# A change to a kernel

A Trainium2 kernel in raw Bass. Each change is traced through the code before it is run; then its result is given, and at the end why.

## The inputs

From the reference program:

~~~python
kernel_name = 'mk_lm_tower_d1_tok_ids2048_r4_0e961c'
~~~

The reference program's inputs, by name, type and shape:

~~~text
x: int32 [2, 1024]
L0_tok_emb_table: float32 [128, 512]
L0_tok_norm_weight: float32 [512]
L0_tok_proj_weight: float32 [512, 512]
L0_attn_wq: float32 [512, 512]
L0_attn_wk: float32 [512, 128]
L0_attn_wv: float32 [512, 128]
L0_attn_wo: float32 [512, 512]
L0_ffn_w_gate: float32 [2048, 512]
L0_ffn_w_up: float32 [2048, 512]
L0_ffn_w_down: float32 [512, 2048]
~~~

## The kernel

This version passes the check below. Parts that the changes do not touch are left out, as marked.

~~~python
import concourse.bass as bass
from concourse import mybir
from contextlib import ExitStack
ALU = mybir.AluOpType
ACT = mybir.ActivationFunctionType
AX = mybir.AxisListType
F32 = mybir.dt.float32
F16 = mybir.dt.float16
BF16 = mybir.dt.bfloat16
I32 = mybir.dt.int32
ABSMAX = bass.bass_isa.ReduceOp.max
P = 128
B, SEQ, VOCAB, D = 2, 1024, 128, 512
HEADS, KV, HD = 32, 8, 16
HID = 2048
TOK = B * SEQ
DC = D // P
HC = HID // P
TILES = TOK // P
BLK = 256
TPB = BLK // P
BLOCKS = TOK // BLK
REP = HEADS // KV
GT = KV
GB = GT * TPB
GW = REP * VOCAB
PVW = 2 * HD + 1
SLOTS = HC + 4 * TPB
H0_SLOT, Y_SLOT, YT_SLOT, WO_SLOT, DEV_SLOT, NORM_SLOT, XN_SLOT = (9, 18), (11, 19), (13, 20), (14, 21), (15, 22), (16, 22), (17, 23)
PIECES = [(w, c, p) for w in range(3) for p in ("scale", "split") for c in range(4)]
RING = 3
EPS_RMS, EPS_LN = 1e-6, 1e-5
NEG = -3.0e38
X_UP = 2.0 ** 11
C_UP = 32.0
TINY = 1e-30
U_MAX, U_RED, U_SPLIT, D_BOUND, D_RED = [0, 1, 2, 3], 4, [5, 6, 7, 8], [9, 10, 11, 12], 14
RSQRT_MAGIC = float(0x5F3759DF - (1 << 22) - (1 << 31))
NEWTON = 3
LN_STEPS = 3 + 2 + 2 * NEWTON
def lm_block(nc, x_row, x_col, emb, nw, projT, wq, wk, wv, wo, wgT, wuT, wdT, out):
    ctx = ExitStack()
    with ctx:
        def sb(name, width, dt):
            return ctx.enter_context(nc.sbuf_tensor(name, [P, width], dt))
        def sem(name):
            return ctx.enter_context(nc.semaphore(name))
# ... lines 48 to 57 left out
        Wo = sb("wo_split", 2 * DC * D, F16)
# ... lines 59 to 61 left out
        Va3 = Va[:, :].rearrange("p (g c) -> p g c", g=KV)
        OT = sb("onehot_T", TOK, F16)
        Cn = sb("counts", TILES * VOCAB, F16)
        Pen = sb("unseen_penalty", TILES * VOCAB, BF16)
        xT = sb("xn_T_split", 2 * DC * BLK, F16)
        xTh, xTl = (xT[:, i * DC * BLK:(i + 1) * DC * BLK].rearrange("p (c n) -> p c n", c=DC) for i in (0, 1))
        T = [sb(f"weights{i}", GW, F32) for i in range(4)]
# ... lines 69 to 76 left out
        xn = sb("xn", D, F32)
        th = [sb(f"tanh{i}", BLK, F32) for i in range(2)]
        ffn = sb("ffn_results", 2 * D + 4 * BLK, F32)
# ... lines 80 to 84 left out
        ident = sb("ident", P, F32)
        st = sb("ln_stats", 16, F32)
        sc = sb("scales", 48, F32)
        pm = sb("part_max", 40, F32)
        u32 = Us[:, :].bitcast(F32)
        d32 = Ds[:, :].bitcast(F32)
        t_KE = u32[:, 0:4096].rearrange("p (m h v) -> p m h v", m=4, h=8)
        t_proj = u32[:, 4096:6144].rearrange("p (k n) -> p k n", k=DC)
        t_wq = u32[:, 6144:8192].rearrange("p (k n) -> p k n", k=DC)
        t_wo = d32[:, 0:2048]
        t_abs = PVs[0][:, 0:1024].bitcast(F16)
        t_emb, t_en, t_sq, t_h0, t_xt = (d32[:, 2048 + 512 * i:2560 + 512 * i] for i in range(5))
        t_eT = d32[:, 4608:5120].rearrange("p (k u) -> p k u", k=DC)
        t_xtT = d32[:, 5120:5632].rearrange("p (k u) -> p k u", k=DC)
        t_qT = d32[:, 5632:6144].rearrange("p (k u) -> p k u", k=DC)
        t_wk = d32[:, 6144:6656].rearrange("p (k n) -> p k n", k=DC)
        t_wv = d32[:, 6656:7168].rearrange("p (k n) -> p k n", k=DC)
        t_wkr = T[0], T[1], T[2], T[3]
        t_on = Gs[:, 0:2048].bitcast(BF16)
        t_xb = Gs[:, 2048:6144].bitcast(I32)
        g32 = Gs[:, 6144:].bitcast(F32)
        t_iota_r, t_iota_c, t_xc, t_nw, t_mask = (g32[:, 0:128], g32[:, 128:129], g32[:, 132:148],
                                                  g32[:, 148:152], g32[:, 152:160])
        t_xci = g32[:, 160:176].bitcast(I32)
        t_tri, t_ones = (g32[:, 192 + 64 * i:256 + 64 * i].bitcast(BF16) for i in (0, 1))
        stage = [gated[:, 0:4096].bitcast(F32), gated[:, 4096:8192].bitcast(F32), ffn[:, 0:HID]]
        bank = [ctx.enter_context(nc.psum_tensor(f"bank{i}", [P, 512], F32)) for i in range(8)]
        b_S, b_tail, b_WT, b_PV = bank[:4]
        b_ffn = bank[4:]
        x_in, emb_in, proj_in, qkv_in, wo_in = (sem(n) for n in ("x_in", "emb_in", "proj_in", "qkv_in", "wo_in"))
        stage_in = [sem(f"stage{i}_in") for i in range(RING)]
        stage_used = [sem(f"stage{i}_used") for i in range(RING)]
        consts = sem("consts")
        passed = sem("waits_passed")
        cstep = sem("const_step")
        vstep, astep = sem("vector_step"), sem("scalar_step")
        onehot = sem("onehot")
        cnt_up = sem("counts_scaled")
        cnt_mm, cnt_ev = sem("counts_mm"), sem("counts_evacuated")
        tab = {n: sem("tab_" + n) for n in ("ssq1", "en", "eT_mm", "eT", "proj", "ssq2", "h0", "h0hi", "xt", "xtT_mm", "xtT",
                                            "wkr", "q_mm", "k_mm", "v_mm", "q", "ke", "s_mm", "maxes", "reduced",
                                            "vwo", "scaled", "hi", "lo", "vone", "fmax")}
        split_hi, split_lo = ([sem(f"{w}_{half}") for w in ("gate", "up", "down")] for half in ("hi", "lo"))
        red = [sem(f"{w}_reduced") for w in ("gate", "up", "down")]
        bound = [sem(f"{w}_bound") for w in ("gate", "up", "down")]
        scaled = [sem(f"{w}_scaled") for w in ("gate", "up", "down")]
# ... lines 131 to 144 left out
        POW = dict(S=0, V=1, wo=2, g=3, u=4, d=5)
        def pw(n):
            return sc[:, POW[n]:POW[n] + 1]
        def col(i):
            return sc[:, i:i + 1]
        s_S, s_V, s_wo, s_g, s_u, s_d = (col(8 + i) for i in range(6))
        c_exp, c_nexp, c_vo, c_tanh, c_out, c_tmp = (col(16 + i) for i in range(6))
        def grp(ap):
            return ap.rearrange("p (h v) -> p h v", h=REP)
        def piece_src(i):
            w, c, _ = PIECES[i]
            if w < 2:
                return (wgT, wuT)[w][c * P:(c + 1) * P, :]
            return wdT.rearrange("(j p) n -> p j n", p=P)[:, 4 * c:4 * c + 4, :]
        def piece_dst(i, half):
            w, c, _ = PIECES[i]
            at = half * DC * HID + c * HID
            return (Gs, Us, Ds)[w][:, at:at + HID]
        def wait_apart(eng, signal, value):
            eng.wait_ge(signal, value)
            eng.sem_inc(passed, 1)
        def arrived(eng, i):
            eng.wait_ge(stage_in[i % RING], 16 * (i // RING + 1))
        def piece(w, purpose, c):
            return PIECES.index((w, c, purpose))
        block = ctx.enter_context(nc.Block())
        @block.sync
        def _(sp):
            sp.sem_inc(fin_rdy, TPB)
            for k in range(TPB):
                sp.sem_inc(stored[k], 16)
            sp.dma_start(t_xci, x_col).then_inc(x_in, 16)
            sp.dma_start(t_xb, x_row.partition_broadcast(P)).then_inc(x_in, 16)
            sp.dma_start(t_emb, emb).then_inc(emb_in, 16)
            sp.dma_start(t_nw, nw).then_inc(emb_in, 16)
            sp.dma_start(t_proj, projT.rearrange("(k p) n -> p k n", p=P)).then_inc(proj_in, 16)
            sp.dma_start(t_wk, wk.rearrange("(k p) n -> p k n", p=P)).then_inc(qkv_in, 16)
            sp.dma_start(t_wq, wq.rearrange("(k p) n -> p k n", p=P)).then_inc(qkv_in, 16)
            sp.dma_start(t_wv, wv.rearrange("(k p) n -> p k n", p=P)).then_inc(qkv_in, 16)
            sp.dma_start(t_wo.rearrange("p (k n) -> p k n", k=DC),
                         wo.rearrange("(k p) n -> p k n", p=P)).then_inc(wo_in, 16)
            for i, (w, _, _) in enumerate(PIECES):
                if i >= RING:
                    sp.wait_ge(stage_used[i % RING], i // RING)
                dst = stage[i % RING]
                if w == 2:
                    dst = dst.rearrange("p (j n) -> p j n", j=4)
                sp.dma_start(dst, piece_src(i)).then_inc(stage_in[i % RING], 16)
            with sp.Fori(0, BLOCKS) as m:
                for k in range(TPB):
                    sp.wait_ge(fin_rdy, m * TPB + TPB + k + 1)
                    sp.dma_start(out[bass.ds(m * BLK + k * P, P), :], outs[k][:, :]).then_inc(stored[k], 16)
            for k in range(TPB):
                sp.wait_ge(stored[k], 16 * BLOCKS + 16)
        @block.gpsimd
        def _(pool):
# ... lines 201 to 222 left out
                                     .broadcast_to([P, KV, REP, HD]))
            last.then_inc(tab["wkr"], 1)
            pool.wait_ge(tab["maxes"], 1)
            g.partition_all_reduce(pm[:, 16:20], pm[:, 0:4], P, ABSMAX).then_inc(tab["reduced"], 1)
            def reduce_bound(w):
                pool.wait_ge(bound[w], 4 if w == 2 else 1)
                if w == 2:
                    g.partition_all_reduce(pm[:, 24:28], pm[:, 4:8], P, ABSMAX).then_inc(red[w], 1)
                else:
                    g.partition_all_reduce(pm[:, 20:21], pm[:, 12:13], P, ABSMAX).then_inc(red[w], 1)
            def prep(s):
                if s == U_RED:
                    reduce_bound(1)
                if s == D_RED:
                    reduce_bound(2)
            def slots(n, att, ffn, m):
                if ffn:
                    pool.wait_ge(fin_rdy, m * TPB + TPB)
                    wait_apart(pool, h1_rdy, m * TPB + TPB)
                    g.tensor_copy(h1c[0][:, :], h1n[0][:, :])
                    g.tensor_copy(h1c[1][:, :], h1n[1][:, :]).then_inc(h1_cp, 1)
                for s in range(SLOTS):
                    if att and s < GB:
                        k = s // GT
                        wait_apart(pool, exp_done, n * GB + s + 1)
                        w = grp(T[s % 4][:, :])
                        cs = Cn[:, bass.ds(n * BLK + k * P, P)].unsqueeze(1).broadcast_to([P, REP, VOCAB])
                        g.tensor_tensor(w, w, cs, ALU.mult).then_inc(w_rdy, 1)
                    if ffn and 1 <= s <= HC:
                        j = s - 1
                        pool.wait_ge(gt_hi, m * HC + j + 1)
                        g.tensor_tensor(gtl[:, j, :], g2[j % 2][:, :], gth[:, j, :], ALU.subtract).then_inc(gt_lo, 1)
                    for k in range(TPB):
                        if att and s == Y_SLOT[k]:
                            pool.wait_ge(pv_ev, n * GB + GT * k + GT)
                            if not isinstance(n, int) or n * TPB + k > 0:
                                pool.wait_ge(yt_rdy, n * TPB + k)
                            pv = PVs[k][:, :].rearrange("p (h c) -> p h c", h=HEADS)
                            yv = y[:, :].rearrange("p (h d) -> p h d", h=HEADS)
                            g.tensor_tensor(yv, pv[:, :, 0:HD], pv[:, :, HD:2 * HD], ALU.add).then_inc(num_rdy, 1)
                            pool.wait_ge(num_rdy, n * TPB + k + 1)
                            pool.wait_ge(rd_rdy, n * TPB + k + 1)
                            g.tensor_tensor(yv, yv, rden[k][:, :].unsqueeze(2).broadcast_to([P, HEADS, HD]),
                                            ALU.mult).then_inc(y_rdy, 1)
                    if not ffn:
                        prep(s)
# ... lines 269 to 273 left out
        def _(act):
            a = nc.scalar
            act.wait_ge(emb_in, 32)
            a.activation(t_sq, t_emb, ACT.Square, accum_out=st[:, 0:1]).then_inc(tab["ssq1"], 1)
            for i in range(4):
                act.wait_ge(cnt_mm, i + 1)
                a.activation(Cn[:, i * 512:(i + 1) * 512], bank[i][:, :], ACT.Copy, scale=C_UP).then_inc(cnt_up, 1)
            act.wait_ge(tab["proj"], 1)
            act.wait_ge(tab["ssq1"], 1)
            a.activation(t_sq, bank[5][:, :], ACT.Square, accum_out=st[:, 1:2]).then_inc(tab["ssq2"], 1)
            act.wait_ge(tab["h0"], 1)
            a.activation(H0[:, 0:D], t_h0, ACT.Copy, scale=X_UP).then_inc(tab["h0hi"], 1)
            act.wait_ge(wo_in, 16)
            a.activation(t_abs, t_wo, ACT.Abs,
                         accum_out=pm[:, 2:3]).then_inc(tab["fmax"], 1)
            act.wait_ge(tab["xtT_mm"], 1)
            a.activation(t_xtT.rearrange("p k u -> p (k u)"), bank[4][:, :], ACT.Copy).then_inc(tab["xtT"], 1)
            act.wait_ge(tab["q_mm"], 1)
            a.activation(t_qT.rearrange("p k u -> p (k u)"), bank[6][:, :], ACT.Copy).then_inc(tab["q"], 1)
            act.wait_ge(tab["scaled"], 1)
            for i in range(8):
                a.activation(Sh[:, i * 512:(i + 1) * 512], bank[i][:, :], ACT.Copy, scale=s_S).then_inc(tab["hi"], 1)
            vs = xn[:, 0:P].rearrange("p (g d) -> p g d", g=KV)
            a.activation(Va3[:, :, 0:HD], vs, ACT.Copy, scale=s_V).then_inc(tab["hi"], 1)
            a.activation(Wo[:, 0:DC * D], t_wo, ACT.Copy, scale=s_wo).then_inc(tab["hi"], 1)
            def split_high(w, c):
                i = piece(w, "split", c)
                arrived(act, i)
                if c == 0 and w:
                    act.wait_ge(scaled[w], 1)
                a.activation(piece_dst(i, 0), stage[i % RING], ACT.Copy,
                             scale=(s_g, s_u, s_d)[w]).then_inc(split_hi[w], 1)
            def prep(s):
                if s in U_SPLIT:
                    split_high(1, U_SPLIT.index(s))
                if s in D_BOUND:
                    c = D_BOUND.index(s)
                    i = piece(2, "scale", c)
                    arrived(act, i)
                    a.activation(stage[i % RING], stage[i % RING], ACT.Abs,
                                 accum_out=pm[:, 4 + c:5 + c]).then_inc(bound[2], 1)
                    act.wait_ge(bound[2], c + 1)
                    act.sem_inc(stage_used[i % RING], 1)
            for c in range(4):
                split_high(0, c)
            def slots(n, att, ffn, m):
                for s in range(SLOTS):
                    if ffn and 1 <= s <= HC:
                        j = s - 1
                        act.wait_ge(gu_rdy, m * HC + j + 1)
                        if j > 1:
                            act.wait_ge(a_rdy, m * HC + j - 1)
                        a.activation(th[j % 2][:, :], b_ffn[j % 4][:, 0:BLK], ACT.Tanh, scale=c_tanh).then_inc(th_rdy, 1)
                    if att and 2 <= s < GB + 2:
                        q = s - 2
                        act.wait_ge(wt_rdy, n * GB + q + 1)
                        if not isinstance(n, int) or n * GB + q - 1 > 0:
                            act.wait_ge(pv_rdy, n * GB + q - 1)
                        a.activation(WTh[q % 2][:, :], b_WT[:, :], ACT.Copy).then_inc(wt_hi, 1)
                    if att and s < GB:
                        act.wait_ge(bias_rdy, n * GB + s + 1)
                        for h in range(REP):
                            t = T[s % 4][:, h * VOCAB:(h + 1) * VOCAB]
                            last = a.activation(t, t, ACT.Exp, bias=nm[s % 4][:, h:h + 1], scale=c_exp)
                        last.then_inc(exp_done, 1)
                    if att and 3 <= s < GB + 3:
                        k, hg = divmod(s - 3, GT)
                        act.wait_ge(pv_rdy, n * GB + s - 2)
                        if hg == 0 and (not isinstance(n, int) or n * TPB + k - 1 > 0):
                            act.wait_ge(y_rdy, n * TPB + k - 1)
                        w = REP * PVW
                        a.activation(PVs[k][:, hg * w:(hg + 1) * w], b_PV[:, 0:w], ACT.Copy).then_inc(pv_ev, 1)
                    if ffn and 1 <= s <= HC:
                        j = s - 1
                        act.wait_ge(g2_rdy, m * HC + j + 1)
                        a.activation(gth[:, j, :], g2[j % 2][:, :], ACT.Copy).then_inc(gt_hi, 1)
                    for k in range(TPB):
                        if att and s == H0_SLOT[k]:
                            act.wait_ge(h0_rdy, n * TPB + k + 1)
                            if not isinstance(n, int) or n * TPB + k > 0:
                                act.wait_ge(h1_rdy, n * TPB + k)
                            a.activation(h0s[:, :], b_tail[:, :], ACT.Copy, scale=1.0 / X_UP).then_inc(h0_ev, 1)
                        if att and s == YT_SLOT[k]:
                            act.wait_ge(yt_rdy, n * TPB + k + 1)
                            if not isinstance(n, int) or n * TPB + k > 0:
                                act.wait_ge(wo_rdy, n * TPB + k)
                            a.activation(yT[:, 0:D], b_tail[:, :], ACT.Copy).then_inc(yt_hi, 1)
                        if att and s == XN_SLOT[k]:
                            act.wait_ge(xt_rdy, n * TPB + k + 1)
                            if ffn:
                                act.wait_ge(gu_rdy, m * HC + HC)
                            a.activation(xTh[:, :, k * P:(k + 1) * P],
                                         b_tail[:, :].rearrange("p (c n) -> p c n", c=DC),
                                         ACT.Copy, scale=X_UP).then_inc(xt_hi, 1)
                    if not ffn:
                        prep(s)
# ... lines 370 to 376 left out
        def _(dve):
            v = nc.vector
            steps = [0]
            def link(ins):
                steps[0] += 1
                ins.then_inc(vstep, 1)
                dve.wait_ge(vstep, steps[0])
            def rsqrt(half, y0, tmp, chain):
                chain(v.tensor_scalar(tmp.bitcast(I32), half.bitcast(I32), 1, None, ALU.logical_shift_right))
                chain(v.tensor_scalar(y0.bitcast(I32), tmp.bitcast(I32), -1.0, RSQRT_MAGIC, ALU.mult, ALU.add))
                for _ in range(NEWTON):
                    chain(v.scalar_tensor_tensor(tmp, y0, y0, half, ALU.mult, ALU.mult))
                    chain(v.scalar_tensor_tensor(y0, tmp, 1.5, y0, ALU.subtract, ALU.mult))
            dve.wait_ge(x_in, 32)
            dve.wait_ge(consts, 1)
            link(v.tensor_copy(t_xc, t_xci))
            v.tensor_tensor(t_on.rearrange("p (t u) -> p t u", t=TILES),
                            t_iota_r.unsqueeze(1).broadcast_to([P, TILES, VOCAB]),
                            t_xc.unsqueeze(2).broadcast_to([P, TILES, VOCAB]), ALU.is_equal).then_inc(onehot, 1)
            v.tensor_scalar(OT[:, :], t_xb, t_iota_c, None, ALU.is_equal).then_inc(onehot, 1)
            dve.wait_ge(tab["ssq1"], 1)
            link(v.tensor_scalar(st[:, 2:3], st[:, 0:1], 0.5 / D, 0.5 * EPS_RMS, ALU.mult, ALU.add))
            rsqrt(st[:, 2:3], st[:, 3:4], st[:, 13:14], link)
            v.tensor_scalar(t_en, t_emb, st[:, 3:4], None, ALU.mult).then_inc(tab["en"], 1)
            dve.wait_ge(tab["eT_mm"], 1)
            v.tensor_tensor(t_eT, bank[4][:, :].rearrange("p (k u) -> p k u", k=DC),
                            t_nw.unsqueeze(2).broadcast_to([P, DC, VOCAB]), ALU.mult).then_inc(tab["eT"], 1)
            for i in range(4):
                dve.wait_ge(cnt_up, i + 1)
                v.tensor_scalar(Pen[:, i * 512:(i + 1) * 512], bank[i][:, :], 0.0, NEG, ALU.is_equal,
                                ALU.mult).then_inc(cnt_ev, 1)
            dve.wait_ge(tab["ssq2"], 1)
            link(v.tensor_scalar(st[:, 2:3], st[:, 1:2], 0.5 / D, 0.5 * EPS_RMS, ALU.mult, ALU.add))
            rsqrt(st[:, 2:3], st[:, 3:4], st[:, 13:14], link)
# ... lines 411 to 414 left out
            link(v.tensor_scalar(st[:, 2:3], st[:, 11:12], 0.5, 0.5 * EPS_LN, ALU.mult, ALU.add))
            rsqrt(st[:, 2:3], st[:, 12:13], st[:, 13:14], link)
            v.tensor_scalar(t_xt, t_h0, st[:, 10:11], st[:, 12:13], ALU.subtract, ALU.mult).then_inc(tab["xt"], 1)
            dve.wait_ge(tab["h0hi"], 1)
            v.scalar_tensor_tensor(H0[:, D:2 * D], t_h0, X_UP, H0[:, 0:D], ALU.mult,
                                   ALU.subtract).then_inc(tab["lo"], 1)
            def largest(w, c):
                i = piece(w, "scale", c)
                arrived(dve, i)
                v.tensor_reduce(pm[:, 8 + c:9 + c] if w else sc[:, 36 + c:37 + c], stage[i % RING], AX.X, ALU.max,
                                apply_absolute_value=True).then_inc(stage_used[i % RING], 1)
            for c in range(3):
                largest(0, c)
            dve.wait_ge(tab["k_mm"], 1)
            for m in range(DC):
                last = v.tensor_tensor(t_KE[:, m, :, :],
                                       bank[7][:, m * P:(m + 1) * P].unsqueeze(1).broadcast_to([P, 8, VOCAB]),
                                       t_mask.unsqueeze(2).broadcast_to([P, 8, VOCAB]), ALU.mult)
            last.then_inc(tab["ke"], 1)
            dve.wait_ge(tab["v_mm"], 1)
            v.tensor_copy(xn[:, 0:P], bank[5][:, 0:P]).then_inc(tab["vwo"], 1)
            dve.wait_ge(tab["vwo"], 1)
            v.tensor_reduce(pm[:, 1:2], xn[:, 0:P], AX.X, ALU.max, apply_absolute_value=True)
            largest(0, 3)
            dve.wait_ge(stage_used[piece(0, "scale", 3) % RING], piece(0, "scale", 3) // RING + 1)
            v.tensor_reduce(pm[:, 3:4], sc[:, 36:40], AX.X, ALU.max)
            for i in range(8):
                dve.wait_ge(tab["s_mm"], i + 1)
                last = v.tensor_reduce(pm[:, 28 + i:29 + i], bank[i][:, :], AX.X, ALU.max, apply_absolute_value=True)
            link(last)
            dve.wait_ge(tab["fmax"], 1)
            v.tensor_reduce(pm[:, 0:1], pm[:, 28:36], AX.X, ALU.max).then_inc(tab["maxes"], 1)
            def powers(at, n, done):
                link(v.tensor_scalar(sc[:, 24 + at:24 + at + n], pm[:, 16 + at:16 + at + n], TINY, None, ALU.max))
                link(v.tensor_scalar(sc[:, at:at + n].bitcast(I32), sc[:, 24 + at:24 + at + n].bitcast(I32),
                                     0x7F800000, None, ALU.bitwise_and))
                link(v.reciprocal(sc[:, 32 + at:32 + at + n], sc[:, at:at + n]))
                link(v.tensor_scalar(sc[:, 8 + at:8 + at + n], sc[:, 32 + at:32 + at + n], 2.0 ** 14, None, ALU.mult))
            dve.wait_ge(tab["reduced"], 1)
            powers(0, 4, None)
            v.tensor_scalar(c_tanh, pw("g"), 2.0 ** -26, None, ALU.mult)
            v.tensor_scalar(c_exp, pw("S"), 2.0 ** -14 * HD ** -0.5, None, ALU.mult)
            v.tensor_scalar(c_nexp, pw("S"), -(2.0 ** -14) * HD ** -0.5, None, ALU.mult)
            v.tensor_scalar(c_vo, pw("V"), pw("wo"), 2.0 ** -28, ALU.mult, ALU.mult).then_inc(tab["scaled"], 1)
# ... lines 459 to 462 left out
                                       Sh[:, i * 512:(i + 1) * 512], ALU.mult, ALU.subtract)
            dve.wait_ge(tab["hi"], 9)
            v.scalar_tensor_tensor(Va3[:, :, HD:2 * HD], xn[:, 0:P].rearrange("p (g d) -> p g d", g=KV), s_V,
                                   Va3[:, :, 0:HD], ALU.mult, ALU.subtract)
            dve.wait_ge(tab["hi"], 10)
            v.scalar_tensor_tensor(Wo[:, DC * D:2 * DC * D], t_wo, s_wo, Wo[:, 0:DC * D], ALU.mult,
                                   ALU.subtract).then_inc(tab["lo"], 1)
            def split_low(w, c):
                i = piece(w, "split", c)
                dve.wait_ge(split_hi[w], c + 1)
                v.scalar_tensor_tensor(piece_dst(i, 1), stage[i % RING], (s_g, s_u, s_d)[w], piece_dst(i, 0),
                                       ALU.mult, ALU.subtract).then_inc(stage_used[i % RING], 1)
            def prep(s):
                if s in U_MAX:
                    largest(1, U_MAX.index(s))
                if s == U_MAX[-1]:
                    i = piece(1, "scale", 3)
                    dve.wait_ge(stage_used[i % RING], i // RING + 1)
                    v.tensor_reduce(pm[:, 12:13], pm[:, 8:12], AX.X, ALU.max).then_inc(bound[1], 1)
                if s == U_RED:
                    dve.wait_ge(red[1], 1)
                    powers(4, 1, None)
                    v.tensor_scalar(c_tmp, pw("g"), pw("u"), None, ALU.mult).then_inc(scaled[1], 1)
                if s in U_SPLIT:
                    split_low(1, U_SPLIT.index(s))
                if s == D_RED:
                    dve.wait_ge(red[2], 1)
                    link(v.tensor_reduce(pm[:, 21:22], pm[:, 24:28], AX.X, ALU.max))
                    powers(5, 1, None)
                    v.tensor_scalar(c_out, c_tmp, pw("d"), 2.0 ** -9, ALU.mult, ALU.mult).then_inc(scaled[2], 1)
            for c in range(4):
                split_low(0, c)
            def slots(n, att, ffn, m):
                done = [0] * TPB
                for s in range(SLOTS):
# ... lines 498 to 526 left out
                        def ln_link(ins, k=k):
                            done[k] += 1
                            ins.then_inc(lnstep, 1)
                            dve.wait_ge(lnstep, (n * TPB + k) * LN_STEPS + done[k])
# ... lines 531 to 584 left out
        def _(pe):
            t = nc.tensor
            on = t_on.rearrange("p (t u) -> p t u", t=TILES)
            pe.wait_ge(onehot, 1)
            per = SEQ // P
            for tl in range(TILES):
                first = tl // per * per
# ... lines 592 to 594 left out
                    last = t.matmul(o, t_ones, on[:, e, :], start=False, stop=e == tl - 1)
                if tl % 4 == 3:
                    last.then_inc(cnt_mm, 1)
            pe.wait_ge(tab["en"], 1)
            for k in range(DC):
                last = t.transpose(bank[4][:, k * P:(k + 1) * P], t_en[:, k * P:(k + 1) * P], ident[:, :])
            last.then_inc(tab["eT_mm"], 1)
            pe.wait_ge(tab["eT"], 1)
            pe.wait_ge(proj_in, 16)
            for k in range(DC):
                last = t.matmul(bank[5][:, :], t_eT[:, k, :], t_proj[:, k, :], start=k == 0, stop=k == DC - 1)
            last.then_inc(tab["proj"], 1)
            pe.wait_ge(tab["xt"], 1)
            for k in range(DC):
                last = t.transpose(bank[4][:, k * P:(k + 1) * P], t_xt[:, k * P:(k + 1) * P], ident[:, :])
            last.then_inc(tab["xtT_mm"], 1)
            pe.wait_ge(tab["xtT"], 1)
            pe.wait_ge(tab["wkr"], 1)
            for m in range(DC):
                for k in range(DC):
                    last = t.matmul(bank[7][:, m * P:(m + 1) * P], t_wkr[k][:, m * P:(m + 1) * P], t_xtT[:, k, :],
                                    start=k == 0, stop=k == DC - 1)
            last.then_inc(tab["k_mm"], 1)
            for m in range(DC):
                for k in range(DC):
                    last = t.matmul(bank[6][:, m * P:(m + 1) * P], t_wq[:, k, m * P:(m + 1) * P], t_xtT[:, k, :],
                                    start=k == 0, stop=k == DC - 1)
            last.then_inc(tab["q_mm"], 1)
            for k in range(DC):
                last = t.matmul(bank[5][:, 0:P], t_xtT[:, k, :], t_wv[:, k, :], start=k == 0, stop=k == DC - 1)
            last.then_inc(tab["v_mm"], 1)
            pe.wait_ge(cnt_ev, 4)
            pe.wait_ge(tab["q"], 1)
            pe.wait_ge(tab["ke"], 1)
            pe.wait_ge(tab["vwo"], 1)
            for i in range(8):
                m, half = divmod(i, 2)
                t.matmul(bank[i][:, :], t_qT[:, m, :], t_KE[:, m, 4 * half:4 * half + 4, :],
                         start=True, stop=True).then_inc(tab["s_mm"], 1)
            pe.wait_ge(tab["lo"], 2)
            pe.wait_ge(tab["vone"], 1)
            pe.wait_ge(onehot, 2)
            def slots(n, att, ffn, m):
                for s in range(SLOTS):
# ... lines 639 to 664 left out
                    for k in range(TPB):
# ... lines 666 to 677 left out
                                last = t.transpose(b_tail[:, c * P:(c + 1) * P], y[:, c * P:(c + 1) * P], ident[:, :])
                            last.then_inc(yt_rdy, 1)
                        if att and s == WO_SLOT[k]:
                            pe.wait_ge(yt_lo, tl + 1)
                            for c in range(DC):
                                yh, yl = (yT[:, i * D + c * P:i * D + (c + 1) * P] for i in (0, 1))
                                t.matmul(b_tail[:, :], yh, Woh[:, c, :], start=c == 0, stop=False)
# ... lines 685 to 733 left out
def kernel(**inputs):
# ... lines 735 to 754 left out
    for name, a in lay.items():
        a = np.ascontiguousarray(a)
        arrays[f"in_{name}"] = a
        args.append(nc.dram_tensor(f"in_{name}", a.shape, mybir.dt.from_np(a.dtype), kind="ExternalInput").ap())
    args.append(nc.dram_tensor("out_rows_dram", (TOK, D), F32, kind="ExternalOutput").ap())
# ... lines 760 to 763 left out
~~~

## The check

Each version is built for the chip and then run in the instruction-level simulator with its race detector on. The run must end, and the outputs must be finite and agree with the reference within bounds. A version can fail by a data race, a semaphore race, a deadlock, NaN or inf, wrong values, a read of memory that it has not written, or a refusal by the build. The simulator fills memory that was never written with NaN and refuses most reads of bytes that still belong to an earlier tile.

## Change 1, to the kernel above

~~~diff
--- before.py
+++ after.py
@@ -27,14 +27,15 @@
 PVW = 2 * HD + 1
 SLOTS = HC + 4 * TPB
 H0_SLOT, Y_SLOT, YT_SLOT, WO_SLOT, DEV_SLOT, NORM_SLOT, XN_SLOT = (9, 18), (11, 19), (13, 20), (14, 21), (15, 22), (16, 22), (17, 23)
-PIECES = [(w, c, p) for w in range(3) for p in ("scale", "split") for c in range(4)]
+PIECES = [(w, c, p) for p in ("scale", "split") for w in range(3) for c in range(4)]
 RING = 3
 EPS_RMS, EPS_LN = 1e-6, 1e-5
 NEG = -3.0e38
 X_UP = 2.0 ** 11
 C_UP = 32.0
 TINY = 1e-30
-U_MAX, U_RED, U_SPLIT, D_BOUND, D_RED = [0, 1, 2, 3], 4, [5, 6, 7, 8], [9, 10, 11, 12], 14
+G_MAX, G_RED, U_MAX, U_RED, D_BOUND, D_RED = [0, 1, 2, 3], 4, [4, 5, 6, 7], 8, [8, 9, 10, 11], 13
+G_SPLIT, U_SPLIT, WO_SPLIT = [12, 14, 16, 17], [18, 19, 20, 21], 10
 RSQRT_MAGIC = float(0x5F3759DF - (1 << 22) - (1 << 31))
 NEWTON = 3
 LN_STEPS = 3 + 2 + 2 * NEWTON
@@ -111,7 +112,7 @@
         bank = [ctx.enter_context(nc.psum_tensor(f"bank{i}", [P, 512], F32)) for i in range(8)]
         b_S, b_tail, b_WT, b_PV = bank[:4]
         b_ffn = bank[4:]
-        x_in, emb_in, proj_in, qkv_in, wo_in = (sem(n) for n in ("x_in", "emb_in", "proj_in", "qkv_in", "wo_in"))
+        x_in, xb_in, emb_in, proj_in, qkv_in, wo_in = (sem(n) for n in ("x_in", "xb_in", "emb_in", "proj_in", "qkv_in", "wo_in"))
         stage_in = [sem(f"stage{i}_in") for i in range(RING)]
         stage_used = [sem(f"stage{i}_used") for i in range(RING)]
         consts = sem("consts")
@@ -120,7 +121,9 @@
         vstep, astep = sem("vector_step"), sem("scalar_step")
         onehot = sem("onehot")
         cnt_up = sem("counts_scaled")
+        wo_hi, wo_lo = sem("wo_hi"), sem("wo_lo")
         cnt_mm, cnt_ev = sem("counts_mm"), sem("counts_evacuated")
+        k_bank, q_bank = (7, 4), (6, 5)
         tab = {n: sem("tab_" + n) for n in ("ssq1", "en", "eT_mm", "eT", "proj", "ssq2", "h0", "h0hi", "xt", "xtT_mm", "xtT",
                                             "wkr", "q_mm", "k_mm", "v_mm", "q", "ke", "s_mm", "maxes", "reduced",
                                             "vwo", "scaled", "hi", "lo", "vone", "fmax")}
@@ -174,13 +177,13 @@
             for k in range(TPB):
                 sp.sem_inc(stored[k], 16)
             sp.dma_start(t_xci, x_col).then_inc(x_in, 16)
-            sp.dma_start(t_xb, x_row.partition_broadcast(P)).then_inc(x_in, 16)
             sp.dma_start(t_emb, emb).then_inc(emb_in, 16)
             sp.dma_start(t_nw, nw).then_inc(emb_in, 16)
             sp.dma_start(t_proj, projT.rearrange("(k p) n -> p k n", p=P)).then_inc(proj_in, 16)
             sp.dma_start(t_wk, wk.rearrange("(k p) n -> p k n", p=P)).then_inc(qkv_in, 16)
             sp.dma_start(t_wq, wq.rearrange("(k p) n -> p k n", p=P)).then_inc(qkv_in, 16)
             sp.dma_start(t_wv, wv.rearrange("(k p) n -> p k n", p=P)).then_inc(qkv_in, 16)
+            sp.dma_start(t_xb, x_row.partition_broadcast(P)).then_inc(xb_in, 16)
             sp.dma_start(t_wo.rearrange("p (k n) -> p k n", k=DC),
                          wo.rearrange("(k p) n -> p k n", p=P)).then_inc(wo_in, 16)
             for i, (w, _, _) in enumerate(PIECES):
@@ -223,14 +226,16 @@
                                      .broadcast_to([P, KV, REP, HD]))
             last.then_inc(tab["wkr"], 1)
             pool.wait_ge(tab["maxes"], 1)
-            g.partition_all_reduce(pm[:, 16:20], pm[:, 0:4], P, ABSMAX).then_inc(tab["reduced"], 1)
+            g.partition_all_reduce(pm[:, 16:19], pm[:, 0:3], P, ABSMAX).then_inc(tab["reduced"], 1)
             def reduce_bound(w):
                 pool.wait_ge(bound[w], 4 if w == 2 else 1)
                 if w == 2:
                     g.partition_all_reduce(pm[:, 24:28], pm[:, 4:8], P, ABSMAX).then_inc(red[w], 1)
                 else:
-                    g.partition_all_reduce(pm[:, 20:21], pm[:, 12:13], P, ABSMAX).then_inc(red[w], 1)
+                    g.partition_all_reduce(pm[:, 19 + w:20 + w], pm[:, 12 + w:13 + w], P, ABSMAX).then_inc(red[w], 1)
             def prep(s):
+                if s == G_RED:
+                    reduce_bound(0)
                 if s == U_RED:
                     reduce_bound(1)
                 if s == D_RED:
@@ -275,37 +280,41 @@
             a = nc.scalar
             act.wait_ge(emb_in, 32)
             a.activation(t_sq, t_emb, ACT.Square, accum_out=st[:, 0:1]).then_inc(tab["ssq1"], 1)
-            for i in range(4):
-                act.wait_ge(cnt_mm, i + 1)
-                a.activation(Cn[:, i * 512:(i + 1) * 512], bank[i][:, :], ACT.Copy, scale=C_UP).then_inc(cnt_up, 1)
             act.wait_ge(tab["proj"], 1)
             act.wait_ge(tab["ssq1"], 1)
             a.activation(t_sq, bank[5][:, :], ACT.Square, accum_out=st[:, 1:2]).then_inc(tab["ssq2"], 1)
             act.wait_ge(tab["h0"], 1)
             a.activation(H0[:, 0:D], t_h0, ACT.Copy, scale=X_UP).then_inc(tab["h0hi"], 1)
-            act.wait_ge(wo_in, 16)
-            a.activation(t_abs, t_wo, ACT.Abs,
-                         accum_out=pm[:, 2:3]).then_inc(tab["fmax"], 1)
             act.wait_ge(tab["xtT_mm"], 1)
             a.activation(t_xtT.rearrange("p k u -> p (k u)"), bank[4][:, :], ACT.Copy).then_inc(tab["xtT"], 1)
-            act.wait_ge(tab["q_mm"], 1)
-            a.activation(t_qT.rearrange("p k u -> p (k u)"), bank[6][:, :], ACT.Copy).then_inc(tab["q"], 1)
+            for i in range(4):
+                act.wait_ge(cnt_mm, i + 1)
+                a.activation(Cn[:, i * 512:(i + 1) * 512], bank[i][:, :], ACT.Copy, scale=C_UP).then_inc(cnt_up, 1)
+            act.wait_ge(tab["v_mm"], 1)
+            a.activation(xn[:, 0:P], bank[5][:, 0:P], ACT.Copy).then_inc(tab["vwo"], 1)
+            for m in range(DC):
+                act.wait_ge(tab["q_mm"], m + 1)
+                a.activation(t_qT[:, m, :], bank[q_bank[m % 2]][:, m * P:(m + 1) * P], ACT.Copy).then_inc(tab["q"], 1)
+            act.wait_ge(wo_in, 16)
+            a.activation(t_abs, t_wo, ACT.Abs, accum_out=pm[:, 2:3]).then_inc(tab["fmax"], 1)
             act.wait_ge(tab["scaled"], 1)
             for i in range(8):
                 a.activation(Sh[:, i * 512:(i + 1) * 512], bank[i][:, :], ACT.Copy, scale=s_S).then_inc(tab["hi"], 1)
             vs = xn[:, 0:P].rearrange("p (g d) -> p g d", g=KV)
             a.activation(Va3[:, :, 0:HD], vs, ACT.Copy, scale=s_V).then_inc(tab["hi"], 1)
-            a.activation(Wo[:, 0:DC * D], t_wo, ACT.Copy, scale=s_wo).then_inc(tab["hi"], 1)
             def split_high(w, c):
                 i = piece(w, "split", c)
                 arrived(act, i)
-                if c == 0 and w:
+                if c == 0:
                     act.wait_ge(scaled[w], 1)
                 a.activation(piece_dst(i, 0), stage[i % RING], ACT.Copy,
                              scale=(s_g, s_u, s_d)[w]).then_inc(split_hi[w], 1)
             def prep(s):
-                if s in U_SPLIT:
-                    split_high(1, U_SPLIT.index(s))
+                if s == WO_SPLIT - 1:
+                    a.activation(Wo[:, 0:DC * D], t_wo, ACT.Copy, scale=s_wo).then_inc(wo_hi, 1)
+                for w, at in ((0, G_SPLIT), (1, U_SPLIT)):
+                    if s + 1 in at:
+                        split_high(w, at.index(s + 1))
                 if s in D_BOUND:
                     c = D_BOUND.index(s)
                     i = piece(2, "scale", c)
@@ -314,8 +323,6 @@
                                  accum_out=pm[:, 4 + c:5 + c]).then_inc(bound[2], 1)
                     act.wait_ge(bound[2], c + 1)
                     act.sem_inc(stage_used[i % RING], 1)
-            for c in range(4):
-                split_high(0, c)
             def slots(n, att, ffn, m):
                 for s in range(SLOTS):
                     if ffn and 1 <= s <= HC:
@@ -387,13 +394,12 @@
                 for _ in range(NEWTON):
                     chain(v.scalar_tensor_tensor(tmp, y0, y0, half, ALU.mult, ALU.mult))
                     chain(v.scalar_tensor_tensor(y0, tmp, 1.5, y0, ALU.subtract, ALU.mult))
-            dve.wait_ge(x_in, 32)
+            dve.wait_ge(x_in, 16)
             dve.wait_ge(consts, 1)
             link(v.tensor_copy(t_xc, t_xci))
             v.tensor_tensor(t_on.rearrange("p (t u) -> p t u", t=TILES),
                             t_iota_r.unsqueeze(1).broadcast_to([P, TILES, VOCAB]),
                             t_xc.unsqueeze(2).broadcast_to([P, TILES, VOCAB]), ALU.is_equal).then_inc(onehot, 1)
-            v.tensor_scalar(OT[:, :], t_xb, t_iota_c, None, ALU.is_equal).then_inc(onehot, 1)
             dve.wait_ge(tab["ssq1"], 1)
             link(v.tensor_scalar(st[:, 2:3], st[:, 0:1], 0.5 / D, 0.5 * EPS_RMS, ALU.mult, ALU.add))
             rsqrt(st[:, 2:3], st[:, 3:4], st[:, 13:14], link)
@@ -401,10 +407,6 @@
             dve.wait_ge(tab["eT_mm"], 1)
             v.tensor_tensor(t_eT, bank[4][:, :].rearrange("p (k u) -> p k u", k=DC),
                             t_nw.unsqueeze(2).broadcast_to([P, DC, VOCAB]), ALU.mult).then_inc(tab["eT"], 1)
-            for i in range(4):
-                dve.wait_ge(cnt_up, i + 1)
-                v.tensor_scalar(Pen[:, i * 512:(i + 1) * 512], bank[i][:, :], 0.0, NEG, ALU.is_equal,
-                                ALU.mult).then_inc(cnt_ev, 1)
             dve.wait_ge(tab["ssq2"], 1)
             link(v.tensor_scalar(st[:, 2:3], st[:, 1:2], 0.5 / D, 0.5 * EPS_RMS, ALU.mult, ALU.add))
             rsqrt(st[:, 2:3], st[:, 3:4], st[:, 13:14], link)
@@ -415,44 +417,46 @@
             link(v.tensor_scalar(st[:, 2:3], st[:, 11:12], 0.5, 0.5 * EPS_LN, ALU.mult, ALU.add))
             rsqrt(st[:, 2:3], st[:, 12:13], st[:, 13:14], link)
             v.tensor_scalar(t_xt, t_h0, st[:, 10:11], st[:, 12:13], ALU.subtract, ALU.mult).then_inc(tab["xt"], 1)
+            dve.wait_ge(xb_in, 16)
+            v.tensor_scalar(OT[:, :], t_xb, t_iota_c, None, ALU.is_equal).then_inc(onehot, 1)
             dve.wait_ge(tab["h0hi"], 1)
             v.scalar_tensor_tensor(H0[:, D:2 * D], t_h0, X_UP, H0[:, 0:D], ALU.mult,
                                    ALU.subtract).then_inc(tab["lo"], 1)
             def largest(w, c):
                 i = piece(w, "scale", c)
                 arrived(dve, i)
-                v.tensor_reduce(pm[:, 8 + c:9 + c] if w else sc[:, 36 + c:37 + c], stage[i % RING], AX.X, ALU.max,
+                v.tensor_reduce(pm[:, 8 + c:9 + c], stage[i % RING], AX.X, ALU.max,
                                 apply_absolute_value=True).then_inc(stage_used[i % RING], 1)
-            for c in range(3):
-                largest(0, c)
-            dve.wait_ge(tab["k_mm"], 1)
+            def seen(i):
+                dve.wait_ge(cnt_up, i + 1)
+                v.tensor_scalar(Pen[:, i * 512:(i + 1) * 512], bank[i][:, :], 0.0, NEG, ALU.is_equal,
+                                ALU.mult).then_inc(cnt_ev, 1)
+            def score_max(i):
+                dve.wait_ge(tab["s_mm"], i + 1)
+                return v.tensor_reduce(pm[:, 28 + i:29 + i], bank[i][:, :], AX.X, ALU.max, apply_absolute_value=True)
             for m in range(DC):
-                last = v.tensor_tensor(t_KE[:, m, :, :],
-                                       bank[7][:, m * P:(m + 1) * P].unsqueeze(1).broadcast_to([P, 8, VOCAB]),
-                                       t_mask.unsqueeze(2).broadcast_to([P, 8, VOCAB]), ALU.mult)
-            last.then_inc(tab["ke"], 1)
-            dve.wait_ge(tab["v_mm"], 1)
-            v.tensor_copy(xn[:, 0:P], bank[5][:, 0:P]).then_inc(tab["vwo"], 1)
+                dve.wait_ge(tab["k_mm"], m + 1)
+                v.tensor_tensor(t_KE[:, m, :, :],
+                                bank[k_bank[m % 2]][:, m * P:(m + 1) * P].unsqueeze(1).broadcast_to([P, 8, VOCAB]),
+                                t_mask.unsqueeze(2).broadcast_to([P, 8, VOCAB]), ALU.mult).then_inc(tab["ke"], 1)
+                for i in (2 * m, 2 * m + 1):
+                    if m < 2:
+                        seen(i)
             dve.wait_ge(tab["vwo"], 1)
             v.tensor_reduce(pm[:, 1:2], xn[:, 0:P], AX.X, ALU.max, apply_absolute_value=True)
-            largest(0, 3)
-            dve.wait_ge(stage_used[piece(0, "scale", 3) % RING], piece(0, "scale", 3) // RING + 1)
-            v.tensor_reduce(pm[:, 3:4], sc[:, 36:40], AX.X, ALU.max)
             for i in range(8):
-                dve.wait_ge(tab["s_mm"], i + 1)
-                last = v.tensor_reduce(pm[:, 28 + i:29 + i], bank[i][:, :], AX.X, ALU.max, apply_absolute_value=True)
+                last = score_max(i)
             link(last)
             dve.wait_ge(tab["fmax"], 1)
             v.tensor_reduce(pm[:, 0:1], pm[:, 28:36], AX.X, ALU.max).then_inc(tab["maxes"], 1)
-            def powers(at, n, done):
+            def powers(at, n):
                 link(v.tensor_scalar(sc[:, 24 + at:24 + at + n], pm[:, 16 + at:16 + at + n], TINY, None, ALU.max))
                 link(v.tensor_scalar(sc[:, at:at + n].bitcast(I32), sc[:, 24 + at:24 + at + n].bitcast(I32),
                                      0x7F800000, None, ALU.bitwise_and))
                 link(v.reciprocal(sc[:, 32 + at:32 + at + n], sc[:, at:at + n]))
                 link(v.tensor_scalar(sc[:, 8 + at:8 + at + n], sc[:, 32 + at:32 + at + n], 2.0 ** 14, None, ALU.mult))
             dve.wait_ge(tab["reduced"], 1)
-            powers(0, 4, None)
-            v.tensor_scalar(c_tanh, pw("g"), 2.0 ** -26, None, ALU.mult)
+            powers(0, 3)
             v.tensor_scalar(c_exp, pw("S"), 2.0 ** -14 * HD ** -0.5, None, ALU.mult)
             v.tensor_scalar(c_nexp, pw("S"), -(2.0 ** -14) * HD ** -0.5, None, ALU.mult)
             v.tensor_scalar(c_vo, pw("V"), pw("wo"), 2.0 ** -28, ALU.mult, ALU.mult).then_inc(tab["scaled"], 1)
@@ -463,35 +467,40 @@
                                        Sh[:, i * 512:(i + 1) * 512], ALU.mult, ALU.subtract)
             dve.wait_ge(tab["hi"], 9)
             v.scalar_tensor_tensor(Va3[:, :, HD:2 * HD], xn[:, 0:P].rearrange("p (g d) -> p g d", g=KV), s_V,
-                                   Va3[:, :, 0:HD], ALU.mult, ALU.subtract)
-            dve.wait_ge(tab["hi"], 10)
-            v.scalar_tensor_tensor(Wo[:, DC * D:2 * DC * D], t_wo, s_wo, Wo[:, 0:DC * D], ALU.mult,
-                                   ALU.subtract).then_inc(tab["lo"], 1)
+                                   Va3[:, :, 0:HD], ALU.mult, ALU.subtract).then_inc(tab["lo"], 1)
             def split_low(w, c):
                 i = piece(w, "split", c)
                 dve.wait_ge(split_hi[w], c + 1)
                 v.scalar_tensor_tensor(piece_dst(i, 1), stage[i % RING], (s_g, s_u, s_d)[w], piece_dst(i, 0),
                                        ALU.mult, ALU.subtract).then_inc(stage_used[i % RING], 1)
             def prep(s):
-                if s in U_MAX:
-                    largest(1, U_MAX.index(s))
-                if s == U_MAX[-1]:
-                    i = piece(1, "scale", 3)
-                    dve.wait_ge(stage_used[i % RING], i // RING + 1)
-                    v.tensor_reduce(pm[:, 12:13], pm[:, 8:12], AX.X, ALU.max).then_inc(bound[1], 1)
+                if s == G_RED:
+                    dve.wait_ge(red[0], 1)
+                    powers(3, 1)
+                    v.tensor_scalar(c_tanh, pw("g"), 2.0 ** -26, None, ALU.mult).then_inc(scaled[0], 1)
+                for w, at in ((0, G_MAX), (1, U_MAX)):
+                    if s in at:
+                        largest(w, at.index(s))
+                    if s == at[-1]:
+                        i = piece(w, "scale", 3)
+                        dve.wait_ge(stage_used[i % RING], i // RING + 1)
+                        v.tensor_reduce(pm[:, 12 + w:13 + w], pm[:, 8:12], AX.X, ALU.max).then_inc(bound[w], 1)
                 if s == U_RED:
                     dve.wait_ge(red[1], 1)
-                    powers(4, 1, None)
+                    powers(4, 1)
                     v.tensor_scalar(c_tmp, pw("g"), pw("u"), None, ALU.mult).then_inc(scaled[1], 1)
-                if s in U_SPLIT:
-                    split_low(1, U_SPLIT.index(s))
+                if s == WO_SPLIT:
+                    dve.wait_ge(wo_hi, 1)
+                    v.scalar_tensor_tensor(Wo[:, DC * D:2 * DC * D], t_wo, s_wo, Wo[:, 0:DC * D], ALU.mult,
+                                           ALU.subtract).then_inc(wo_lo, 1)
+                for w, at in ((0, G_SPLIT), (1, U_SPLIT)):
+                    if s in at:
+                        split_low(w, at.index(s))
                 if s == D_RED:
                     dve.wait_ge(red[2], 1)
                     link(v.tensor_reduce(pm[:, 21:22], pm[:, 24:28], AX.X, ALU.max))
-                    powers(5, 1, None)
+                    powers(5, 1)
                     v.tensor_scalar(c_out, c_tmp, pw("d"), 2.0 ** -9, ALU.mult, ALU.mult).then_inc(scaled[2], 1)
-            for c in range(4):
-                split_low(0, c)
             def slots(n, att, ffn, m):
                 done = [0] * TPB
                 for s in range(SLOTS):
@@ -585,6 +594,15 @@
         def _(pe):
             t = nc.tensor
             on = t_on.rearrange("p (t u) -> p t u", t=TILES)
+            pe.wait_ge(tab["en"], 1)
+            for k in range(DC):
+                last = t.transpose(bank[4][:, k * P:(k + 1) * P], t_en[:, k * P:(k + 1) * P], ident[:, :])
+            last.then_inc(tab["eT_mm"], 1)
+            pe.wait_ge(tab["eT"], 1)
+            pe.wait_ge(proj_in, 16)
+            for k in range(DC):
+                last = t.matmul(bank[5][:, :], t_eT[:, k, :], t_proj[:, k, :], start=k == 0, stop=k == DC - 1)
+            last.then_inc(tab["proj"], 1)
             pe.wait_ge(onehot, 1)
             per = SEQ // P
             for tl in range(TILES):
@@ -595,42 +613,40 @@
                     last = t.matmul(o, t_ones, on[:, e, :], start=False, stop=e == tl - 1)
                 if tl % 4 == 3:
                     last.then_inc(cnt_mm, 1)
-            pe.wait_ge(tab["en"], 1)
-            for k in range(DC):
-                last = t.transpose(bank[4][:, k * P:(k + 1) * P], t_en[:, k * P:(k + 1) * P], ident[:, :])
-            last.then_inc(tab["eT_mm"], 1)
-            pe.wait_ge(tab["eT"], 1)
-            pe.wait_ge(proj_in, 16)
-            for k in range(DC):
-                last = t.matmul(bank[5][:, :], t_eT[:, k, :], t_proj[:, k, :], start=k == 0, stop=k == DC - 1)
-            last.then_inc(tab["proj"], 1)
             pe.wait_ge(tab["xt"], 1)
             for k in range(DC):
                 last = t.transpose(bank[4][:, k * P:(k + 1) * P], t_xt[:, k * P:(k + 1) * P], ident[:, :])
             last.then_inc(tab["xtT_mm"], 1)
             pe.wait_ge(tab["xtT"], 1)
             pe.wait_ge(tab["wkr"], 1)
-            for m in range(DC):
-                for k in range(DC):
-                    last = t.matmul(bank[7][:, m * P:(m + 1) * P], t_wkr[k][:, m * P:(m + 1) * P], t_xtT[:, k, :],
-                                    start=k == 0, stop=k == DC - 1)
-            last.then_inc(tab["k_mm"], 1)
-            for m in range(DC):
-                for k in range(DC):
-                    last = t.matmul(bank[6][:, m * P:(m + 1) * P], t_wq[:, k, m * P:(m + 1) * P], t_xtT[:, k, :],
-                                    start=k == 0, stop=k == DC - 1)
-            last.then_inc(tab["q_mm"], 1)
             for k in range(DC):
                 last = t.matmul(bank[5][:, 0:P], t_xtT[:, k, :], t_wv[:, k, :], start=k == 0, stop=k == DC - 1)
             last.then_inc(tab["v_mm"], 1)
-            pe.wait_ge(cnt_ev, 4)
-            pe.wait_ge(tab["q"], 1)
-            pe.wait_ge(tab["ke"], 1)
-            pe.wait_ge(tab["vwo"], 1)
-            for i in range(8):
-                m, half = divmod(i, 2)
-                t.matmul(bank[i][:, :], t_qT[:, m, :], t_KE[:, m, 4 * half:4 * half + 4, :],
-                         start=True, stop=True).then_inc(tab["s_mm"], 1)
+            def vocabulary_scores(m):
+                pe.wait_ge(tab["ke"], DC if m >= 2 else m + 1)
+                pe.wait_ge(tab["q"], DC if m >= 2 else m + 1)
+                if m < 2:
+                    pe.wait_ge(cnt_ev, 2 * m + 2)
+                for half in (0, 1):
+                    t.matmul(bank[2 * m + half][:, :], t_qT[:, m, :], t_KE[:, m, 4 * half:4 * half + 4, :],
+                             start=True, stop=True).then_inc(tab["s_mm"], 1)
+            for m in range(DC):
+                if m == 1:
+                    pe.wait_ge(tab["vwo"], 1)
+                if m >= 2:
+                    pe.wait_ge(tab["ke"], m - 1)
+                    pe.wait_ge(tab["q"], m - 1)
+                for k in range(DC):
+                    last = t.matmul(bank[k_bank[m % 2]][:, m * P:(m + 1) * P], t_wkr[k][:, m * P:(m + 1) * P], t_xtT[:, k, :],
+                                    start=k == 0, stop=k == DC - 1)
+                last.then_inc(tab["k_mm"], 1)
+                for k in range(DC):
+                    last = t.matmul(bank[q_bank[m % 2]][:, m * P:(m + 1) * P], t_wq[:, k, m * P:(m + 1) * P], t_xtT[:, k, :],
+                                    start=k == 0, stop=k == DC - 1)
+                last.then_inc(tab["q_mm"], 1)
+                if m >= 1:
+                    vocabulary_scores(m - 1)
+            vocabulary_scores(DC - 1)
             pe.wait_ge(tab["lo"], 2)
             pe.wait_ge(tab["vone"], 1)
             pe.wait_ge(onehot, 2)
@@ -678,6 +694,8 @@
                                 last = t.transpose(b_tail[:, c * P:(c + 1) * P], y[:, c * P:(c + 1) * P], ident[:, :])
                             last.then_inc(yt_rdy, 1)
                         if att and s == WO_SLOT[k]:
+                            if not ffn and k == 0:
+                                pe.wait_ge(wo_lo, 1)
                             pe.wait_ge(yt_lo, tl + 1)
                             for c in range(DC):
                                 yh, yl = (yT[:, i * D + c * P:i * D + (c + 1) * P] for i in (0, 1))
~~~

### Trace

1. Hunks in order.
- `PIECES` now runs all 12 scale pieces (gate 0-3, up 4-7, down 8-11), then all splits (gate 12-15, up 16-19, down 20-23). New slot lists `G_MAX`, `G_RED`, `G_SPLIT`, `WO_SPLIT`.
- New semaphores `xb_in`, `wo_hi`, `wo_lo`; `k_bank = (7, 4)`, `q_bank = (6, 5)`.
- SP: the `t_xb` load moves later and signals `xb_in`.
- Pool: the first all-reduce shrinks to `pm[:, 0:3]`; `reduce_bound(0)` is added.
- ACT: the `Cn` copies and the `t_abs` pass move; the `xn` copy comes from DVE; `t_qT` is copied per `m`; the `Wo` high half and gate splits move into `prep`.
- DVE: `OT` and `Pen` move; `t_KE` goes per `m`; gate maxima, gate power and the `Wo` low half move into `prep`.
- PE: counts follow the projection; k, q and score matmuls interleave; a wait on `wo_lo` is added.

2. Loads. `x_in` now has one DMA and the wait is 16. `xb_in` reaches 16 before `OT` reads `t_xb`. `onehot` is 1 after `t_on` and 2 after `OT`, both from DVE; PE waits for 1 and then 2.

3. Bank 5 early. Projection, then the ACT Square (`ssq2`), then DVE reads leading to `xt`. The v matmul waits on `tab["xtT"]`, which follows from `xt`. ACT copies it to `xn` after `v_mm`. The q matmul for m=1 writes bank 5 only after `pe.wait_ge(tab["vwo"], 1)`. Closed.

4. Banks 4, 6, 7 in the k/q loop.
- m=0: k to bank 7, q to bank 6.
- m=1: k to bank 4, whose ACT reader finished at `xtT`; q to bank 5.
- m=2: waits `ke>=1`, `q>=1`, covering the readers of banks 7 and 6.
- m=3: waits `ke>=2`, `q>=2`, covering banks 4 and 5.
- `vocabulary_scores(0)` writes banks 0 and 1 after `cnt_ev>=2`, and `(1)` writes banks 2 and 3 after `cnt_ev>=4`. `seen(i)` waits `cnt_up>=i+1`, so both readers are done.
- `(2)` and `(3)` wait `ke>=4`, `q>=4` before banks 4-7.

Can this deadlock? DVE runs KE0, seen 0 and 1, then KE1, which needs `k_mm>=2`. PE m=1 needs only `vwo`, which ACT gives after the `Cn` copies and `v_mm`. No cycle forms.

5. Counts. `tab["hi"]` now totals 9 and DVE waits for 9. `tab["lo"]` gets one from `H0` and one from the `Va3` low half, so PE's wait for 2 is met. The `Sh` low writes precede that on DVE.

6. The ring, slot `i % 3`, with SP waiting `stage_used[i%3] >= i//3`.
- DVE frees pieces 0-3 at s=0-3 and 4-7 at s=4-7.
- ACT frees 8-11 at s=8-11.
- Piece 12 needs `stage_used[0]>=4`: pieces 0, 3, 6, 9. ACT splits it at s=11, after piece 11. DVE frees it at s=12.
- Piece 15 needs piece 12 freed; ACT uses it at s=16. Piece 19 needs piece 16, freed at s=18; ACT uses it at s=20.

The increments on each slot follow that slot's load, so every wait value has one meaning. The down splits lie in left-out lines.

7. `pm` reuse. At s=3 DVE waits for `stage_used[0]>=2`, then reduces `pm[:, 8:12]` into `pm[:, 12:13]` and raises `bound[0]`. At s=4 `dve.wait_ge(red[0], 1)` precedes `largest(1, 0)`, which overwrites `pm[:, 8:9]`. `red[0]` follows `bound[0]` through Pool, so the overwrite is ordered. `powers(3, 1)` reads `pm[:, 19:20]`, which `reduce_bound(0)` writes; `powers(4, 1)` reads `pm[:, 20:21]`, written from `pm[:, 13:14]`. Indices agree. `c_tanh` signals `scaled[0]`, which ACT waits on at gate c=0.

8. Aliases under the moved splits. Gate high halves write `Gs[:, 0:8192]`, over `t_on`, `t_xb` and `g32`. They now run at s≥11, after `tab["scaled"]`, which follows the score matmuls and so all those readers. Up splits overwrite `t_KE`, `t_proj` and `t_wq`, which PE last read in those same matmuls or earlier.

9. `t_wo` is `d32[:, 0:2048]`, inside `Ds`. ACT reads it at s=9 and DVE at s=10. The down splits overwrite it later, in left-out lines; piece 20 loads only after piece 17 is freed by DVE at s=19, which follows s=10. PE reads `Wo` at s=14 after `wo_lo`, which follows `wo_hi`. Closed.

10. `t_abs` aliases `PVs[0]`. It is still written before `scaled` and signals `fmax`, which DVE waits on before `maxes`. The first `PVs[0]` write comes later on ACT, behind `scaled`.

11. `xn[:, 0:P]` lifetime. ACT reads it for the `Va3` high half (`hi` 9) and DVE for the low half, both before the slots. DVE's max over it waits on `vwo`. `pm[:, 1:2]` has no increment of its own, but `link(last)` follows it on DVE before `maxes`.

12. Does the move of `OT` open a hole in the first slot? PE waits `onehot>=2` as before. `Cn` is read by Pool behind `exp_done`, later on ACT than the copies. `Pen` is written earlier on DVE than its slots, and PE waits `cnt_ev>=4` before score matmuls whose `s_mm` DVE waits for ahead of the slots.

13. The T buffers. `t_wkr` is `T[0..3]`, read by the k matmuls; the slots write `T` after `scaled`, which needs `s_mm=8`.

14. Can the longer `prep` block the attention slots? DVE s=4 waits on `red[0]`. Pool reaches its s=4 `prep` after `exp_done>=5`, which needs ACT's `bias_rdy>=5`, raised by DVE in the body of slot 4 or earlier. The old `U_RED=4` has this shape; it holds if `prep` ends the slot on DVE, as it does on Pool and ACT. At s=8 the same chain needs `exp_done>=9`: ACT's slot-8 body precedes its `prep(8)`, whose piece 8 needs piece 5, freed at DVE s=5. At s=13 `red[2]` needs `bound[2]=4` from ACT s=11, and `exp_done>=14`: ACT `prep(11)` needs piece 12 (piece 9 freed by ACT itself) and `scaled[0]`. ACT `prep(13)` needs piece 13 (piece 10 freed). DVE s=12 needs `split_hi` from ACT s=11. Every wait points backward. The DVE slot body is left out, so the place of `prep` there is unseen.

15. PSUM readers. ACT reads q banks while DVE reads k banks, always distinct. DVE `score_max(i)` finishes before `scaled`, then ACT reads. The Trainium skill, PSUM — Partial Sum Buffer, makes two engines on one bank a collision. PE writes bank 4 columns 128-256 (m=1) while DVE reads bank 7 and ACT bank 6, so none collide. The count matmuls on banks 0-3 face no reader until `cnt_mm`.

16. Weighing. No printed line shows an unordered access, a miscount or a cycle. The riskiest new access is the m=2 and m=3 rewrite of banks 7, 6, 4 and 5, closed by `pe.wait_ge(tab["ke"], m - 1)` and `pe.wait_ge(tab["q"], m - 1)`. Remaining doubt lies in same-engine pairs without their own semaphore and in the left-out lines. The forecast is a pass, with a data race the likeliest alternative.

Verdict before the run: it passes the check (chance of passing: 66 in 100).

### Result

The version passed the check.

## Why change 1 passed

A near version failed with a data race:

~~~text
PsumBankConflict: PSUM bank conflict (core 0): DVE READ(bank7) and the earlier PE WRITE(bank7) both use PSUM bank 7, partitions 0-31, and nothing orders them: the earlier instruction is PE instruction #100 and engine DVE is only synchronized with PE instructions through #92.
Prior Instruction I-2258 :  PE Matmult out=[dt.float32@bank7_set+128:[[512, 128], [1, 128]]] in=[dt.float32@down_split_set+5504:[[8192, 128], [1, 128]], dt.float32@weights3_set+128:[[512, 128], [1, 128]]] start_tensor_calc=False stop_tensor_calc=True tile_size=(128, 128) tile_position=(0, 0)  update:S[tab_k_mm]++1
[cut]
~~~

From that version to this one:

~~~diff
--- before.py
+++ after.py
@@ -124,4 +124,5 @@
         wo_hi, wo_lo = sem("wo_hi"), sem("wo_lo")
         cnt_mm, cnt_ev = sem("counts_mm"), sem("counts_evacuated")
+        k_bank, q_bank = (7, 4), (6, 5)
         tab = {n: sem("tab_" + n) for n in ("ssq1", "en", "eT_mm", "eT", "proj", "ssq2", "h0", "h0hi", "xt", "xtT_mm", "xtT",
                                             "wkr", "q_mm", "k_mm", "v_mm", "q", "ke", "s_mm", "maxes", "reduced",
@@ -294,5 +295,5 @@
             for m in range(DC):
                 act.wait_ge(tab["q_mm"], m + 1)
-                a.activation(t_qT[:, m, :], bank[6][:, m * P:(m + 1) * P], ACT.Copy).then_inc(tab["q"], 1)
+                a.activation(t_qT[:, m, :], bank[q_bank[m % 2]][:, m * P:(m + 1) * P], ACT.Copy).then_inc(tab["q"], 1)
             act.wait_ge(wo_in, 16)
             a.activation(t_abs, t_wo, ACT.Abs, accum_out=pm[:, 2:3]).then_inc(tab["fmax"], 1)
@@ -437,5 +438,5 @@
                 dve.wait_ge(tab["k_mm"], m + 1)
                 v.tensor_tensor(t_KE[:, m, :, :],
-                                bank[7][:, m * P:(m + 1) * P].unsqueeze(1).broadcast_to([P, 8, VOCAB]),
+                                bank[k_bank[m % 2]][:, m * P:(m + 1) * P].unsqueeze(1).broadcast_to([P, 8, VOCAB]),
                                 t_mask.unsqueeze(2).broadcast_to([P, 8, VOCAB]), ALU.mult).then_inc(tab["ke"], 1)
                 for i in (2 * m, 2 * m + 1):
@@ -623,20 +624,23 @@
             last.then_inc(tab["v_mm"], 1)
             def vocabulary_scores(m):
-                pe.wait_ge(tab["ke"], DC if m == DC - 1 else m + 1)
-                pe.wait_ge(tab["q"], DC if m == DC - 1 else m + 1)
+                pe.wait_ge(tab["ke"], DC if m >= 2 else m + 1)
+                pe.wait_ge(tab["q"], DC if m >= 2 else m + 1)
                 if m < 2:
                     pe.wait_ge(cnt_ev, 2 * m + 2)
-                if m == 2:
-                    pe.wait_ge(tab["vwo"], 1)
                 for half in (0, 1):
                     t.matmul(bank[2 * m + half][:, :], t_qT[:, m, :], t_KE[:, m, 4 * half:4 * half + 4, :],
                              start=True, stop=True).then_inc(tab["s_mm"], 1)
             for m in range(DC):
+                if m == 1:
+                    pe.wait_ge(tab["vwo"], 1)
+                if m >= 2:
+                    pe.wait_ge(tab["ke"], m - 1)
+                    pe.wait_ge(tab["q"], m - 1)
                 for k in range(DC):
-                    last = t.matmul(bank[7][:, m * P:(m + 1) * P], t_wkr[k][:, m * P:(m + 1) * P], t_xtT[:, k, :],
+                    last = t.matmul(bank[k_bank[m % 2]][:, m * P:(m + 1) * P], t_wkr[k][:, m * P:(m + 1) * P], t_xtT[:, k, :],
                                     start=k == 0, stop=k == DC - 1)
                 last.then_inc(tab["k_mm"], 1)
                 for k in range(DC):
-                    last = t.matmul(bank[6][:, m * P:(m + 1) * P], t_wq[:, k, m * P:(m + 1) * P], t_xtT[:, k, :],
+                    last = t.matmul(bank[q_bank[m % 2]][:, m * P:(m + 1) * P], t_wq[:, k, m * P:(m + 1) * P], t_xtT[:, k, :],
                                     start=k == 0, stop=k == DC - 1)
                 last.then_inc(tab["q_mm"], 1)
~~~

The weakest place is the interleaved k/q loop, where DVE and ACT read chunk m while PE writes chunk m+1. The rule, from the message and from the Trainium skill, PSUM — Partial Sum Buffer, is that two engines on one bank and quadrant collide even at disjoint columns.

The near version kept every k chunk in `bank[7]`. The message names the last k matmul of m=1: `bank7_set+128`, `weights3_set+128`, and `down_split_set+5504`, which is `t_xtT` at 5120 + 3·128. The DVE read is the m=0 `t_KE` product, which waits only for `k_mm` 1; every later DVE read of bank 7 stands behind the wait for `k_mm` 2. The gap from #92 to #100 matches the four q matmuls of m=0 and the four k matmuls of m=1. No PE wait on `ke` stands before that matmul. The original kernel raised `k_mm` once, after all four chunks.

`k_bank, q_bank = (7, 4), (6, 5)` sends m=1 to other banks, and `pe.wait_ge(tab["vwo"], 1)` frees bank 5 for it. Reuse at m=2 and m=3 follows `ke` and `q` of 1 and 2, waited in `vocabulary_scores(m - 1)` of the previous trip and again under `if m >= 2:`. `DC if m >= 2 else m + 1` keeps the scores for m=2 off banks 4 and 5 until the m=3 readers finish. The version is not run on a chip.

The trace in hindsight. Steps 4 and 15 decided it: m=1 goes to banks 4 and 5, apart from the readers of 7 and 6.

Step 6 is false in "ACT splits it at s=11, after piece 11": in ACT's `prep`, `split_high` stands before the `D_BOUND` block, so piece 12 precedes piece 11. Piece 12 needs only piece 9 freed, at s=9.

Step 16 credits the `m - 1` waits, which repeat values already waited in `vocabulary_scores`; the near run puts the risk at m=1.

Steps 3, 6, 9 and 14 rested partly on left-out lines. The pass settles, for the simulator, that the place of DVE's `prep`, the down splits and the same-engine pairs cause no fault.

To carry over. When one wait for a whole PSUM bank is split into per-chunk waits so that readers overlap the matmuls, check each trip by bank rather than by column. Where the chunks share a quadrant, as here, the next chunk needs another bank or an order behind the reader, such as a wait, and so does every later writer of the borrowed banks.
